# A change to a kernel

A Trainium2 kernel in raw Bass. Each change is traced through the code before it is run; then its result is given, and at the end why.

## The inputs

From the reference program:

~~~python
kernel_name = 'mk_decoder_postln_d1_seqx_r8_0e14db'
~~~

The reference program's inputs, by name, type and shape:

~~~text
x: float32 [32, 56, 128]
ctx_1024: float32 [32, 1500, 128]
L0_attn_w_attn: float32 [128, 384]
L0_attn_b_attn: float32 [384]
L0_attn_w_proj: float32 [128, 128]
L0_attn_b_proj: float32 [128]
L0_xattn_wq: float32 [128, 128]
L0_xattn_wk: float32 [128, 128]
L0_xattn_wv: float32 [128, 128]
L0_xattn_wo: float32 [128, 128]
L0_xattn_rel_bias: float32 [32, 16]
L0_ffn_w1_w: float32 [512, 128]
L0_ffn_w1_s: float32 [512]
L0_ffn_w2_w: float32 [512, 128]
L0_ffn_w2_s: float32 [512]
L0_ffn_h1_w: float32 [512, 512]
L0_ffn_h1_s: float32 [512]
L0_ffn_h2_w: float32 [512, 512]
L0_ffn_h2_s: float32 [512]
L0_ffn_w3_w: float32 [128, 512]
L0_ffn_w3_s: float32 [128]
~~~

## The kernel

This version passes the check below. Parts that the changes do not touch are left out, as marked.

~~~python
from contextlib import ExitStack
import numpy as np
import concourse.bass as bass
from concourse import mybir
F32 = mybir.dt.float32
BF16 = mybir.dt.bfloat16
ALU = mybir.AluOpType
ACT = mybir.ActivationFunctionType
AX = mybir.AxisListType
B, T, C, S = 32, 56, 128, 1500
H, DH = 16, 8
HID = 512
P = 128
EPS = 1e-5
TOK = B * T
GB = 8
NG = B // GB
GT = GB * T
TT = 2 * T
NTG = GT // TT
PAIRS = H // 2
SLOTS = 6
KRUNS = (3, 2, 1)
QPART = (0, 0, 0, 1, 1, 2)
ROWS = 2 * SLOTS * DH
C_ROW = ROWS
M_ROW = ROWS + 3
AUG = ROWS + 6
HT = H * T
HALF = HT // 2
ST = -(-S // P)
CH = 500
NCH = S // CH
RING = 3
BODY = 6
TRIPS = 4
NEAR = 146
URANGE = NEAR + T - 1
VG = 6
A_COLS, B_COLS = 3 * T, 2 * T
PIECES = 5
MASKED = -10000000000.0
LOWEST = -3.0e38
def st_rows(j):
# ... lines 45 to 144 stand in the diff
        s_s, s_sm, s_sub, s_e, s_p = (sem(n) for n in ("s", "sm", "sub", "e", "p"))
# ... lines 146 to 182 stand in the diff
                        pe.wait_ge(s_ke, g)
                        pe.wait_ge(s_ve, g)
                    xg = xt[:, g * GT:(g + 1) * GT]
                    nc.tensor.matmul(ps[:, 0, 0:GT], wqkv[:, 0:C], xg, start=True, stop=True).then_inc(s_q, 1)
                    nc.tensor.matmul(ps[:, 1, 0:GT], wqkv[:, C:2 * C], xg, start=True, stop=True).then_inc(s_k, 1)
                    for b in range(GB):
                        mm = nc.tensor.matmul(ps[0:T, 2 + b // 4, (b % 4) * C:(b % 4 + 1) * C],
                                              xt[:, g * GT + b * T:g * GT + (b + 1) * T], wqkv[:, 2 * C:3 * C],
                                              start=True, stop=True)
                    mm.then_inc(s_v, 1)
                if st == 1:
# ... lines 194 to 197 left out
                    for b in range(GB):
                        mm = nc.tensor.matmul(ps[0:T, 4, b * T:(b + 1) * T], qt[:, g, b * T:(b + 1) * T],
                                              kt[:, g, b * T:(b + 1) * T], start=True, stop=True)
                    mm.then_inc(s_s, 1)
                if st == 2:
# ... lines 203 to 208 stand in the diff
                if st == 3:
                    pe.wait_ge(s_pte, g + 1)
# ... lines 211 to 216 stand in the diff
                    mm.then_inc(s_o, 1)
                if st == 4:
                    pe.wait_ge(s_oe, g + 1)
                    if g:
                        pe.wait_ge(s_ye, g)
                    for i in range(NTG):
                        mm = nc.tensor.matmul(ps[0:TT, 7, i * C:(i + 1) * C], at[:, g, i * TT:(i + 1) * TT],
                                              wproj[:, :], start=True, stop=True)
                    mm.then_inc(s_y, 1)
                if st == 5:
# ... lines 227 to 230 left out
                    for i in range(NTG):
                        mm = nc.tensor.transpose(ps[:, 5, i * TT:(i + 1) * TT], m.x1[:, g * NTG + i, :],
                                                 m.ident[0:TT, 0:TT])
                    mm.then_inc(s_x1t, 1)
                if st == 6:
                    pe.wait_ge(s_x1e, g + 1)
                    pe.wait_ge(s_sm, NG)
                    if g:
                        pe.wait_ge(s_qr, g)
# ... lines 240 to 247 stand in the diff
                if st == 1:
                    act.wait_ge(s_sub, g + 1)
                    nc.scalar.activation(sc[:, g, :, :], sc[:, g, :, :], ACT.Exp).then_inc(s_e, 1)
                if st == 3:
                    act.wait_ge(s_o, g + 1)
                    nc.scalar.copy(at[:, g, :], ps[:, 6, 0:GT]).then_inc(s_oe, 1)
                if st == 4:
                    act.wait_ge(s_var, g + 1)
                    act.wait_ge(s_xb, 1)
                    nc.scalar.activation(sd[:, g, :], mv[:, g, :, 1], ACT.Sqrt, bias=eps[:, 0:1]).then_inc(s_sd, 1)
                if st == 5:
                    act.wait_ge(s_x1t, g + 1)
                    nc.scalar.copy(x1t[:, g, :], ps[:, 5, 0:GT]).then_inc(s_x1e, 1)
                if st == 6:
                    act.wait_ge(s_qx, g + 1)
                    nc.scalar.copy(qpart[:, 0, g * GT:(g + 1) * GT], ps[:, 4, 0:GT]).then_inc(s_q1, 1)
        @block.vector
        def _(dve):
            count = [0]
            def link(ins):
# ... lines 268 to 275 stand in the diff
                    dve.wait_ge(s_k, g + 1)
                    nc.vector.tensor_scalar(kt[:, g, :], ps[:, 1, 0:GT], bqk[:, 1:2], None, ALU.add).then_inc(s_ke, 1)
                    dve.wait_ge(s_v, g + 1)
                    nc.vector.tensor_tensor(v[:, g, :, :], ps[0:T, 2:4, :].rearrange("p a (b c) -> p (a b) c", b=4),
                                            bv[:, :].unsqueeze(1).broadcast_to([T, GB, C]), ALU.add).then_inc(s_ve, 1)
                if st == 1:
                    dve.wait_ge(s_s, g + 1)
                    nc.vector.scalar_tensor_tensor(
                        out=scg, in0=ps[0:T, 4, 0:GT].rearrange("p (b s) -> p b s", b=GB), scalar=float(C) ** -0.5,
                        in1=mask[:, :].unsqueeze(1).broadcast_to([T, GB, T]), op0=ALU.mult, op1=ALU.add).then_inc(s_sm, 1)
                    dve.wait_ge(s_sm, g + 1)
                    link(nc.vector.tensor_reduce(smx[:, g, :], scg, AX.X, ALU.max))
                    nc.vector.tensor_tensor(scg, scg, bc(smx), ALU.subtract).then_inc(s_sub, 1)
                if st == 2:
                    dve.wait_ge(s_e, g + 1)
                    link(nc.vector.tensor_reduce(ssum[:, g, :], scg, AX.X, ALU.add))
# ... lines 292 to 294 left out
                    nc.vector.tensor_copy(pt[:, g, :], ps[0:T, 5, 0:GT]).then_inc(s_pte, 1)
                if st == 4:
                    dve.wait_ge(s_y, g + 1)
                    dve.wait_ge(s_xb, 2)
                    nc.vector.tensor_tensor(res[:, g, :, :].rearrange("p i c -> p (i c)"), ps[0:TT, 7, :],
                                            res[:, g, :, :].rearrange("p i c -> p (i c)"),
                                            ALU.add).then_inc(s_ye, 1)
# ... lines 302 to 321 left out
def cross_attention_block(nc, d, m):
    with ExitStack() as ctx:
        sem = lambda n: ctx.enter_context(nc.semaphore("ca_" + n))
        sb = lambda n, sh, dt=F32: ctx.enter_context(nc.sbuf_tensor(n, sh, dt))
        wk, wv = sb("wk", [C, C]), sb("wv", [C, C])
        sel = sb("sel", [P, 2, P])
        ctxt = sb("ctxt", [C, RING, S])
        k_left, kpart = sb("k_left", [C, S]), sb("kpart", [C, 3, S], BF16)
# ... lines 330 to 336 left out
        pv_ps = ctx.enter_context(nc.psum_tensor("pv_ps", [P, 512], F32))
        misc = ctx.enter_context(nc.psum_tensor("misc", [P, 512], F32))
        s_w = sem("w")
        s_ctx = [sem(f"ctx{r}") for r in range(RING)]
        s_kw, s_q = [sem(f"kw{i}") for i in range(3)], [sem(f"q{r}") for r in range(RING)]
        s_kl = [sem(f"kl{r}") for r in range(RING)]
        s_md = [sem(f"md{r}") for r in range(2)]
        s_mx, s_st, s_kp, s_vp, s_nt, s_pv, s_dn = (sem(n) for n in ("mx", "st", "kp", "vp", "nt", "pv", "dn"))
        s_k1, s_kf, s_k2, s_ve, s_ex, s_xr, s_nr, s_dr = (
            sem(n) for n in ("k1", "kf", "k2", "ve", "ex", "xr", "nr", "dr"))
        s_kr, s_k3, s_np = sem("kr"), sem("k3"), sem("np")
        s_mr, s_nb, s_nm, s_rc, s_xh = (sem(n) for n in ("mr", "nb", "nm", "rc", "xh"))
        block = ctx.enter_context(nc.Block())
        def batch(g, u):
            return BODY * g + u
        def run(iteration):
            def whole(eng):
                for b in range(FIRST, 2):
                    iteration(0, b)
                with eng.Fori(0, TRIPS) as g:
                    for k in range(BODY):
                        iteration(g, 2 + k)
                for b in range(2 + BODY * TRIPS, B + 1):
                    iteration(0, b)
# ... lines 361 to 372 stand in the diff
                4: ("v", 0, 1), 5: ("v", 1, 1), 6: ("nmt", 0, 1), 7: ("v", 2, 1)}
        NM, K2, REC_A, REC_B, XH = M0 - 1, 6, 4, 5, 7
        def max_items(g, u, j):
            for i in range(2):
                lag, n = (1, 2 * (j + ST - M0) + i) if j < M0 else (2, 2 * (j - M0) + i)
                if live(g, u + lag):
# ... lines 379 to 385 stand in the diff
                user = misc_user(g, uu, jj)
                if user:
# ... lines 388 to 394 stand in the diff
                        pe.wait_ge(s_dr if kind == "den" else s_nr, n + 1)
                    return
        @block.tensor
        def _(pe):
            pe.wait_ge(s_w, 16 * 4)
            def scores(g, u, j):
                if j == 0:
                    pe.wait_ge(s_md[u % 2], filled(g, u, 2, 48))
                wait(pe, s_ex, batch(g, u) * ST + j - 1)
# ... lines 404 to 410 stand in the diff
                lag, n, c, p = item
# ... lines 412 to 418 stand in the diff
                                 start=True, stop=True).then_inc(s_mx, 1)
            def values_a(g, u, j):
                n = batch(g, u)
                wait(pe, s_ex, n * ST + j + 1)
                if j == 0:
                    wait(pe, s_xr, n)
                    wait(pe, s_ve, 3 * n + 3)
                K = st_rows(j)
                for q in range(4):
                    nc.tensor.matmul(pv_ps[32 * q:32 * q + 32, 0:A_COLS],
                                     m.vals[0:K, u % 2, j, 32 * q:32 * q + 32],
                                     e_sb[0:K, j % RING, q * A_COLS:(q + 1) * A_COLS],
                                     start=(j == 0), stop=(j == ST - 1), skip_group_check=True)
            def values_b(g, u, j):
                K = st_rows(j)
                for i in range(2):
                    q = i + 2 * (j % 2)
                    off = 4 * A_COLS + i * B_COLS
                    mm = nc.tensor.matmul(pv_ps[32 * q:32 * q + 32, A_COLS:A_COLS + B_COLS],
# ... lines 438 to 440 left out
                mm.then_inc(s_pv, 1)
# ... lines 442 to 483 left out
        def _(dve):
            def iteration(g, u):
                b = batch(g, u)
                for j in range(ST):
                    if j < 2 and live(g, u):
                        dve.wait_ge(s_st, b * ST + j + 1)
                        if j == 0:
                            t, near = st_ps[:, 0, :, 0:HALF], m.near_t0[:, :].rearrange("p (a c) -> p a c", a=2)
                        else:
                            t = st_ps[0:NEAR - P, 1, :, 0:HALF].rearrange("p a (h t) -> p a h t", t=T)
                            t = t[:, :, :, T - NEAR + P:T]
                            near = m.near_t1[:, :].rearrange("p (a h t) -> p a h t", a=2, t=T)
                            near = near[:, :, :, T - NEAR + P:T]
                        nc.vector.tensor_tensor(t, t, near, ALU.add).then_inc(s_nb, 1)
                    for lag, n, c, p in max_items(g, u, j):
                        dve.wait_ge(s_mx, (b + lag) * CHUNKS + n + 1)
                        r = (u + lag) % 2
                        ins = nc.vector.tensor_reduce(cmax[:, r, c, p:p + 1],
                                                      max_ps[0:TT, n % 2, (NEAR if c == 0 else 0):CH],
                                                      AX.X, ALU.max)
                        if c == 0:
                            ins = nc.vector.tensor_tensor_reduce(
                                out=near_out[:, n % 2, :], in0=max_ps[0:TT, n % 2, 0:NEAR], in1=m.near_nat[:, p, :],
                                scale=1.0, scalar=LOWEST, op0=ALU.add, op1=ALU.max, accum_out=cmax[:, r, NCH, p:p + 1])
                        ins.then_inc(s_mr, 1)
                    if j == NM and live(g, u + 1):
                        dve.wait_ge(s_mr, (b + 2) * CHUNKS)
                        wait(dve, s_nt, b + 1)
                        nc.vector.tensor_reduce(nmax[:, :], cmax[:, (u + 1) % 2, :, :].rearrange("q c p -> q p c"),
                                                AX.X, ALU.max, negate=True).then_inc(s_nm, 1)
                    if live(g, u - 1):
                        if j == REC_A:
                            dve.wait_ge(s_dr, b)
                            nc.vector.reciprocal(rec[:, 0:A_COLS], den[:, 0:A_COLS]).then_inc(s_rc, 1)
                        if j == REC_B:
                            nc.vector.reciprocal(rec[:, A_COLS:A_COLS + B_COLS],
                                                 den[:, A_COLS:A_COLS + B_COLS]).then_inc(s_rc, 1)
                        if j == XH:
                            dve.wait_ge(s_rc, 2 * b)
                            nc.vector.tensor_tensor(m.xh[:, :, bass.ds((b - 1) * T, T)],
                                                    x_sb[:, :].rearrange("p (i t) -> p i t", i=PIECES),
                                                    rec[:, :].rearrange("p (i t) -> p i t", i=PIECES),
                                                    ALU.mult).then_inc(s_xh, 1)
            run(iteration)(dve)
        @block.scalar
        def _(act):
            def v_copy(n, u, c):
                act.wait_ge(s_vp, 3 * n + c + 1)
                src = misc[:, :].rearrange("p (i n) -> p i n", i=4)
                dst = m.vals[:, u % 2, 4 * c:4 * c + 4, :]
                parts = ((P, 0, 4),) if c < 2 else ((P, 0, 3), (st_rows(ST - 1), 3, 4))
# ... lines 535 to 540 left out
                ins.then_inc(s_ve, 1)
            def iteration(g, u):
                b = batch(g, u)
                for j in range(ST):
                    if live(g, u):
# ... lines 546 to 549 left out
                        wait(act, s_pv, w - RING + 1)
                        K = st_rows(j)
                        nc.scalar.activation(e_sb[0:K, j % RING, :].rearrange("p (a c) -> p a c", a=2),
                                             st_ps[0:K, j % 2, :, 0:HALF], ACT.Exp).then_inc(s_ex, 1)
                    if j == 1 and live(g, u - 1):
                        act.wait_ge(s_pv, b * ST)
                        wait(act, s_xh, b - 1)
                        nc.scalar.copy(x_sb[:, :], pv_ps[:, 0:PIECES * T]).then_inc(s_xr, 1)
                    user = misc_user(g, u, j)
                    if user:
# ... lines 560 to 569 stand in the diff
                        if kind == "v":
                            v_copy(n, u + lag, part)
                        if kind == "den":
                            act.wait_ge(s_dn, n + 1)
                            nc.scalar.copy(den[:, :], misc[:, 0:PIECES * T]).then_inc(s_dr, 1)
                        if kind == "nmt":
                            act.wait_ge(s_nt, n + 1)
                            if live(g, u):
# ... lines 578 to 601 stand in the diff
                    nc.gpsimd.tensor_tensor(nm_left[:, :], nm_left[:, :], nmp[:, 0, :],
                                            ALU.subtract).then_inc(s_np, 1)
                    pool.wait_ge(s_np, done + 2)
# ... lines 605 to 621 stand in the diff
                for a in range(2):
                    sp.dma_start(m.qst[a * SLOTS * DH:(a + 1) * SLOTS * DH, u % RING, :, a * T:(a + 1) * T],
                                 d["qslots"][a, :, :, bass.ds(n * T, T)].rearrange(
# ... lines 625 to 671 stand in the diff
    KC = HID // P
    with ExitStack() as ctx:
        sem = lambda n: ctx.enter_context(nc.semaphore("ff_" + n))
        sb = lambda n, sh, dt=F32: ctx.enter_context(nc.sbuf_tensor(n, sh, dt))
        wo = sb("wo", [P, PIECES, C])
        w1, w2, w3 = sb("w1", [C, HID]), sb("w2", [C, HID]), sb("w3", [P, KC, C])
        h1, h2 = sb("h1", [P, KC, HID]), sb("h2", [P, KC, HID])
        scales, s3 = sb("scales", [P, 4, KC]), sb("s3", [TT, C])
        res, x2 = sb("f_res", [TT, NG, NTG, C]), sb("x2", [TT, NG, NTG, C])
        stats, mv = sb("f_stats", [TT, NG, NTG, 6]), sb("f_mv", [TT, NG, NTG, 2])
        sd, rstd, eps = sb("f_sd", [TT, NG, NTG]), sb("f_rstd", [TT, NG, NTG]), sb("f_eps", [TT, 1])
        x2t = sb("x2t", [C, NG, GT])
        gate, ha, hb = sb("gate", [P, 2, GT]), sb("ha", [P, KC, NG, GT]), sb("hb", [P, KC, NG, GT])
        y3, out = sb("y3", [TT, 2, NTG, C]), sb("out_sb", [TT, NG, NTG, C])
        ps = ctx.enter_context(nc.psum_tensor("ff_ps", [P, 8, 512], F32))
        s_ld, s_y, s_ye, s_var, s_sd, s_x2, s_t, s_te = (sem(n) for n in ("ld", "y", "ye", "var", "sd", "x2", "t", "te"))
        s_mm, s_g, s_u, s_h1, s_h2, s_y3, s_y3e = (sem(n) for n in ("mm", "g", "u", "h1", "h2", "y3", "y3e"))
        s_out, s_o, s_ch, s_eps = (sem(n) for n in ("out", "o", "ch", "eps"))
        block = ctx.enter_context(nc.Block())
        NLD = 16 * 11
# ... lines 692 to 704 left out
        def _(sp):
            sp.dma_start(wo[:, :, :], d["wo"]).then_inc(s_ld, 16)
            for dst, src in ((w1, "w1"), (w2, "w2")):
                sp.dma_start(dst[:, :], d[src]).then_inc(s_ld, 16)
            for dst, src in ((w3, "w3"), (h1, "h1"), (h2, "h2")):
                sp.dma_start(dst[:, :, :], d[src].rearrange("(k p) n -> p k n", p=P)).then_inc(s_ld, 16)
            for i in range(4):
                sp.dma_start(scales[:, i, :], d["scales"][i]).then_inc(s_ld, 16)
            sp.dma_start(s3[:, :], d["s3"].broadcast_to([TT, C])).then_inc(s_ld, 16)
            for g in range(NG):
                sp.wait_ge(s_o, g + 1)
                sp.dma_start(d["out"][g * GT:(g + 1) * GT, :].rearrange("(i p) c -> p i c", p=TT),
                             out[:, g, :, :]).then_inc(s_out, 16)
            sp.wait_ge(s_out, 16 * NG)
        @block.gpsimd
        def _(pool):
            nc.gpsimd.memset(eps[:, :], EPS).then_inc(s_eps, 1)
# ... lines 722 to 776 left out
        def _(act):
            act.wait_ge(s_ld, NLD)
            act.wait_ge(s_eps, 1)
            def deviation(g, last=0):
                act.wait_ge(s_var, last + g + 1)
                nc.scalar.activation(sd[:, g, :], mv[:, g, :, 1], ACT.Sqrt, bias=eps[:, 0:1]).then_inc(s_sd, 1)
            def transposed(g):
                act.wait_ge(s_t, g + 1)
                nc.scalar.copy(x2t[:, g, :], ps[:, 1, 0:GT]).then_inc(s_te, 1)
            deviation(0)
            transposed(0)
            for g in range(NG):
                if g + 1 < NG:
                    deviation(g + 1)
                for o in range(KC):
                    n = number["in", g, o, 0]
                    act.wait_ge(s_mm, n + 1)
                    if g * KC + o >= 2:
                        act.wait_ge(s_u, g * KC + o - 1)
                    nc.scalar.activation(gate[:, o % 2, :], ps[:, bank(n), 0:GT], ACT.Silu,
                                         scale=scales[:, 0, o:o + 1]).then_inc(s_g, 1)
                if g + 1 < NG:
                    transposed(g + 1)
            for kind, row, dst, s in (("h1", 2, hb, s_h1), ("h2", 3, ha, s_h2)):
                for g in range(NG):
                    for o in range(KC):
                        n = number[kind, g, o, 0]
                        act.wait_ge(s_mm, n + 1)
                        nc.scalar.activation(dst[:, o, g, :], ps[:, bank(n), 0:GT], ACT.Gelu,
                                             scale=scales[:, row, o:o + 1]).then_inc(s, 1)
            for g in range(NG):
                deviation(g, NG)
        @block.vector
        def _(dve):
# ... lines 811 to 828 left out
            def first(g):
                dve.wait_ge(s_y, g + 1)
                nc.vector.tensor_tensor(res[:, g, :, :].rearrange("p i c -> p (i c)"), ps[0:TT, 0, :],
                                        m.x1[:, g * NTG:(g + 1) * NTG, :].rearrange("p i c -> p (i c)"),
                                        ALU.add).then_inc(s_ye, 1)
                dve.wait_ge(s_ye, g + 1)
                norm(g, x2, s_x2)
            dve.wait_ge(s_ld, NLD)
            first(0)
            for g in range(NG):
                if g + 1 < NG:
                    first(g + 1)
                for o in range(KC):
# ... lines 842 to 844 left out
                    nc.vector.scalar_tensor_tensor(out=ha[:, o, g, :], in0=ps[:, bank(n), 0:GT],
                                                   scalar=scales[:, 1, o:o + 1], in1=gate[:, o % 2, :],
                                                   op0=ALU.mult, op1=ALU.mult).then_inc(s_u, 1)
            for g in range(NG):
                dve.wait_ge(s_y3, g + 1)
                nc.vector.tensor_tensor(y3[:, g % 2, :, :], ps[0:TT, g % 2, :].rearrange("p (i c) -> p i c", i=NTG),
                                        s3[:, :].unsqueeze(1).broadcast_to([TT, NTG, C]), ALU.mult).then_inc(s_y3e, 1)
                dve.wait_ge(s_y3e, g + 1)
                link(nc.vector.tensor_tensor(res[:, g, :, :], y3[:, g % 2, :, :], x2[:, g, :, :], ALU.add))
                norm(g, out, s_o, NG)
def build(nc, d):
    with ExitStack() as ctx:
        sb = lambda n, sh, dt=F32: ctx.enter_context(nc.sbuf_tensor(n, sh, dt))
        m = Shared()
        m.ident = sb("ident_sb", [P, P])
        m.x1 = sb("x1", [TT, NG * NTG, C])
        m.xh = sb("xh", [P, PIECES, TOK])
        with ExitStack() as inner:
            ib = lambda n, sh, dt=F32: inner.enter_context(nc.sbuf_tensor(n, sh, dt))
            m.near_nat = ib("near_nat", [TT, PAIRS, NEAR])
# ... lines 865 to 871 stand in the diff
def _bucket_start():
    return [1, 2, 3, 4, 5, 6, 7, 8, 12, 16, 23, 32, 46, 64, 91]
def _onehot():
    starts = _bucket_start()
    out = np.zeros((32, URANGE), np.float32)
    for u in range(URANGE):
# ... lines 878 to 899 left out
def kernel(x, ctx_1024, L0_attn_w_attn, L0_attn_b_attn, L0_attn_w_proj, L0_attn_b_proj, L0_xattn_wq, L0_xattn_wk,
# ... lines 901 to 904 left out
    x, ctx = np.asarray(x), np.asarray(ctx_1024)
    flat = x.reshape(TOK, C)
# ... lines 907 to 928 left out
    d["skew"] = nc.dram_tensor("skew", (H, T, URANGE), F32, kind="Internal").ap()
    d["qslots"] = nc.dram_tensor("qslots", (2, SLOTS, C // 2, TOK), BF16, kind="Internal").ap()
    d["kparts"] = nc.dram_tensor("kparts", (RING, 2, 3, C // 2, S), BF16, kind="Internal").ap()
# ... lines 932 to 934 left out
~~~

## The check

Each version is built for the chip and then run in the instruction-level simulator with its race detector on. The run must end, and the outputs must be finite and agree with the reference within bounds. A version can fail by a data race, a semaphore race, a deadlock, NaN or inf, wrong values, a read of memory that it has not written, or a refusal by the build. The simulator fills memory that was never written with NaN and refuses most reads of bytes that still belong to an earlier tile. The race detector takes semaphore waits and drains, with what follows from them, as order. Queue order serves between TensorE's matmuls and transposes, except in the row-tile case below; on another engine it does not order a compute instruction's write after an earlier compute instruction's read, whatever the distance. It also counts as data races, when nothing orders them, two engines on one PSUM bank and 32-partition quadrant, reads included; two matmuls from different row tiles of one tiling mode into one bank and quadrant; and two Pool instructions in which different Q7 cores both read or both write the same 16 partitions, the cores being counted from each operand's start partition. A wait on an engine's compute instruction covers its earlier compute instructions. Most reads of SBUF or PSUM bytes last written under another tensor's name are refused, padding included.

## Change 1, to the kernel above

~~~diff
--- before.py
+++ after.py
@@ -45,100 +45,39 @@
     return min(P, S - j * P)
 class Shared:
     pass
-def setup_block(nc, d, m):
-    with ExitStack() as ctx:
-        sem = lambda n: ctx.enter_context(nc.semaphore(n))
-        rel = ctx.enter_context(nc.sbuf_tensor("rel", [32, H], F32))
-        onehot = ctx.enter_context(nc.sbuf_tensor("onehot", [32, URANGE], F32))
-        u_sb = ctx.enter_context(nc.sbuf_tensor("u_sb", [H, URANGE], F32))
-        far = ctx.enter_context(nc.sbuf_tensor("far", [1, H], F32))
-        c_row = ctx.enter_context(nc.sbuf_tensor("c_row", [1, HT], F32))
-        c_rest = ctx.enter_context(nc.sbuf_tensor("c_rest", [1, HT], F32))
-        c_parts = ctx.enter_context(nc.sbuf_tensor("c_parts", [1, 3, HT], BF16))
-        u_ps = ctx.enter_context(nc.psum_tensor("u_ps", [H, 512], F32))
-        t_ps = ctx.enter_context(nc.psum_tensor("t_ps", [P, 2, 512], F32))
-        s_load, s_c, s_cd = sem("su_load"), sem("su_c"), sem("su_cd")
-        s_mem, s_u, s_ue = sem("su_mem"), sem("su_u"), sem("su_ue")
-        s_ud, s_un, s_t, s_te, s_kz = sem("su_ud"), sem("su_un"), sem("su_t"), sem("su_te"), sem("su_kz")
-        s_cr = sem("su_cr")
-        block = ctx.enter_context(nc.Block())
-        @block.sync
-        def _(sp):
-            sp.dma_start(rel[:, :], d["rel_bias"]).then_inc(s_load, 16)
-            sp.dma_start(onehot[:, :], d["onehot"]).then_inc(s_load, 16)
-            sp.dma_start(m.ident[:, :], d["ident"]).then_inc(s_load, 16)
-            sp.dma_start(far[:, :], d["rel_bias"][31:32, :]).then_inc(s_c, 16)
-            sp.wait_ge(s_ue, 1)
-            sp.dma_start(d["skew"], u_sb[:, :].unsqueeze(1).broadcast_to([H, T, URANGE])).then_inc(s_ud, 16)
-            sp.wait_ge(s_ud, 16)
-            flat = d["skew"].rearrange("(p a) t u -> a p (t u)", a=2)
-            for a in range(2):
-                src = flat[a][:, T - 1:T - 1 + T * (URANGE - 1)].rearrange("p (t u) -> t p u", t=T)
-                sp.dma_start(m.near_nat[a * T:(a + 1) * T, :, :], src[:, :, 0:NEAR]).then_inc(s_un, 16)
-            sp.wait_ge(s_mem, 1)
-            sp.wait_ge(s_cd, 3)
-            for r in range(RING):
-                sp.dma_start(m.qst[C_ROW:C_ROW + 3, r, :, :].rearrange("i p c -> i (p c)"),
-                             c_parts[:, :, :]).then_inc(s_kz, 16)
-            sp.wait_ge(s_kz, 16 * RING)
-        @block.gpsimd
-        def _(pool):
-            areas = [(m.qst[:, :, :, :], 0.0)] + [(m.kst[ROWS:P, r, :, :], 0.0) for r in range(RING)]
-            areas += [(m.kst[ROWS:AUG, r, :, :], 1.0) for r in range(RING)]
-            areas += [(m.vals[:, r, :, :], 1.0) for r in range(2)]
-            for n, (area, value) in enumerate(areas):
-                if n:
-                    pool.wait_ge(s_mem, n)
-                nc.gpsimd.memset(area, value).then_inc(s_mem, 1)
-        @block.tensor
-        def _(pe):
-            pe.wait_ge(s_load, 48)
-            nc.tensor.matmul(u_ps[:, 0:URANGE], rel[:, :], onehot[:, :], start=True, stop=True).then_inc(s_u, 1)
-            pe.wait_ge(s_un, 32)
-            for p in range(PAIRS):
-                if p:
-                    pe.wait_ge(s_te, p)
-                nc.tensor.transpose(t_ps[:, 0, 0:TT], m.near_nat[:, p, 0:P], m.ident[0:TT, 0:TT])
-                nc.tensor.transpose(t_ps[0:NEAR - P, 1, 0:TT], m.near_nat[:, p, P:NEAR],
-                                    m.ident[0:TT, 0:TT]).then_inc(s_t, 1)
-        @block.vector
-        def _(dve):
-            dve.wait_ge(s_c, 16)
-            nc.vector.tensor_copy(c_row[:, :].rearrange("o (h t) -> o h t", h=H),
-                                  far[:, :].unsqueeze(2).broadcast_to([1, H, T])).then_inc(s_cr, 1)
-            dve.wait_ge(s_cr, 1)
-            nc.vector.tensor_copy(c_parts[:, 0, :], c_row[:, :]).then_inc(s_cd, 1)
-            dve.wait_ge(s_cd, 1)
-            nc.vector.tensor_tensor(c_rest[:, :], c_row[:, :], c_parts[:, 0, :], ALU.subtract).then_inc(s_cr, 1)
-            dve.wait_ge(s_cr, 2)
-            nc.vector.tensor_copy(c_parts[:, 1, :], c_rest[:, :]).then_inc(s_cd, 1)
-            dve.wait_ge(s_cd, 2)
-            nc.vector.tensor_tensor(c_parts[:, 2, :], c_rest[:, :], c_parts[:, 1, :], ALU.subtract).then_inc(s_cd, 1)
-            dve.wait_ge(s_u, 1)
-            nc.vector.tensor_copy(u_sb[:, :], u_ps[:, 0:URANGE]).then_inc(s_ue, 1)
-            for p in range(PAIRS):
-                dve.wait_ge(s_t, p + 1)
-                nc.vector.tensor_copy(m.near_t0[:, p * TT:(p + 1) * TT], t_ps[:, 0, 0:TT])
-                nc.vector.tensor_copy(m.near_t1[:, p * TT:(p + 1) * TT],
-                                      t_ps[0:NEAR - P, 1, 0:TT]).then_inc(s_te, 1)
+def stack_k(sp, d, m, u, signal):
+    r = u % RING
+    for a in range(2):
+        row = a * SLOTS * DH
+        for parts in KRUNS:
+            sp.dma_start(m.kst[row:row + parts * DH, r, :, :],
+                         d["kparts"][r, a, 0:parts, :, :].rearrange("i (e p) s -> (i e) p s", e=DH)).then_inc(signal, 16)
+            row += parts * DH
 def self_attention_block(nc, d, m):
     with ExitStack() as ctx:
         sem = lambda n: ctx.enter_context(nc.semaphore("sa_" + n))
         sb = lambda n, sh, dt=F32: ctx.enter_context(nc.sbuf_tensor(n, sh, dt))
         xt = m.xh[:, 0, :]
-        qt, kt, x1t, qrest = (m.xh[:, i, :].rearrange("p (g n) -> p g n", g=NG) for i in (1, 2, 3, 4))
-        res = sb("res", [TT, NG, NTG, C])
+        qt, kt, at, qrest = (m.xh[:, i, :].rearrange("p (g n) -> p g n", g=NG) for i in (1, 2, 3, 4))
+        res = m.x1[:, :, :].rearrange("p (g i) c -> p g i c", g=NG)
         wqkv, wproj, wq = sb("wqkv", [C, 3 * C]), sb("wproj", [C, C]), sb("wq", [C, C])
         bqk, bv, bproj, mask = sb("bqk", [C, 2]), sb("bv", [T, C]), sb("bproj", [TT, C]), sb("mask", [T, T])
         v = sb("v", [T, NG, GB, C])
         sc = sb("sc", [T, NG, GB, T])
-        at = sb("at", [C, NG, GT])
+        x1t = qt
         pt = at[0:T, :, :]
         smx, ssum, srec = sb("smx", [T, NG, GB]), sb("ssum", [T, NG, GB]), sb("srec", [T, NG, GB])
         stats, mv = sb("stats", [TT, NG, NTG, 6]), sb("mv", [TT, NG, NTG, 2])
         sd, rstd = sb("sd", [TT, NG, NTG]), sb("rstd", [TT, NG, NTG])
         qpart = sb("qpart", [C, 3, TOK], BF16)
         eps = sb("eps", [TT, 1])
+        rel, onehot, u_sb = sb("rel", [32, H]), sb("onehot", [32, URANGE]), sb("u_sb", [H, URANGE])
+        far, far_left = sb("far", [1, H]), sb("far_left", [1, H])
+        far_part, c_parts = sb("far_part", [1, 3, H], BF16), sb("c_parts", [1, 3, HT], BF16)
+        ones = sb("ones", [AUG - ROWS, S], BF16)
+        flat = m.vals[:, :, :, :].rearrange("p a b c -> p (a b c)")
+        ctxt, k_left = [flat[:, i * S:(i + 1) * S] for i in range(2)], flat[:, 2 * S:3 * S]
+        wk, kpart = sb("wk0", [C, C]), sb("kpart0", [C, 3, S], BF16)
         ps = ctx.enter_context(nc.psum_tensor("sa_ps", [P, 8, 512], F32))
         s_ld, s_xn = sem("ld"), sem("xn")
         s_q, s_k, s_v, s_qe, s_ke, s_ve = (sem(n) for n in ("q", "k", "v", "qe", "ke", "ve"))
@@ -146,37 +85,112 @@
         s_pt, s_pte, s_o, s_oe, s_y, s_ye = (sem(n) for n in ("pt", "pte", "o", "oe", "y", "ye"))
         s_var, s_sd, s_x1, s_x1t, s_x1e = (sem(n) for n in ("var", "sd", "x1", "x1t", "x1e"))
         s_qx, s_q1, s_qr, s_q3, s_out, s_ch, s_xb = (sem(n) for n in ("qx", "q1", "qr", "q3", "out", "ch", "xb"))
+        s_ur, s_u, s_ue, s_ud, s_un, s_nt, s_nte = (sem(n) for n in ("ur", "u", "ue", "ud", "un", "nt", "nte"))
+        s_far, s_fp, s_fd, s_kz, s_mem, s_id = (sem(n) for n in ("far", "fp", "fd", "kz", "mem", "id"))
+        s_cx = [sem(f"cx{n}") for n in range(RING)]
+        s_wk, s_kp, s_kf, s_kr, s_kw, s_kl = (sem(n) for n in ("wk", "kp", "kf", "kr", "kw", "kl"))
         block = ctx.enter_context(nc.Block())
+        K_AT, K_BANK = {(0, 0): 0, (2, 0): 1, (3, 2): 2}, (6, 6, 2)
+        NEAR_AT = {(3, 3): 0, (3, 4): 1}
         tau_stages = [(tau - st, st) for tau in range(NG + 6) for st in range(7) if 0 <= tau - st < NG]
-        NLD = 16 * 8
+        NLD = 16 * 9
         @block.sync
         def _(sp):
+            sp.dma_start(rel[:, :], d["rel_bias"]).then_inc(s_ur, 16)
+            sp.dma_start(onehot[:, :], d["onehot"]).then_inc(s_ur, 16)
+            sp.dma_start(wk[:, :], d["wk"]).then_inc(s_wk, 16)
+            sp.dma_start(ctxt[0], d["ctxT"][0:C, :]).then_inc(s_cx[0], 16)
             for dst, src in ((wqkv, d["w_attn"]), (bqk, d["b_qk"]), (wproj, d["w_proj"]),
                              (wq, d["wq"]), (mask, d["mask"])):
                 sp.dma_start(dst[:, :], src).then_inc(s_ld, 16)
             sp.dma_start(xt, d["xT"]).then_inc(s_ld, 16)
             sp.dma_start(bv[:, :], d["b_v"].broadcast_to([T, C])).then_inc(s_ld, 16)
             sp.dma_start(bproj[:, :], d["b_proj"].broadcast_to([TT, C])).then_inc(s_ld, 16)
-            sp.dma_start(res[:, :, :, :].rearrange("p g i c -> p (g i) c"),
-                         d["x"].rearrange("(i p) c -> p i c", p=TT)).then_inc(s_xn, 16)
+            sp.dma_start(m.ident[:, :], d["ident"]).then_inc(s_ld, 16)
+            sp.dma_start(m.x1[:, :, :], d["x"].rearrange("(i p) c -> p i c", p=TT)).then_inc(s_xn, 16)
+            sp.dma_start(far[:, :], d["rel_bias"][31:32, :]).then_inc(s_far, 16)
+            sp.wait_ge(s_ue, 1)
+            sp.dma_start(d["skew"], u_sb[:, :].unsqueeze(1).broadcast_to([H, T, URANGE])).then_inc(s_ud, 16)
+            sp.dma_start(ctxt[1], d["ctxT"][C:2 * C, :]).then_inc(s_cx[1], 16)
+            sp.wait_ge(s_mem, 2)
+            sp.dma_start(m.kst[ROWS:AUG, :, :, :].rearrange("k r p s -> k (r p) s"),
+                         ones[:, :].unsqueeze(1).broadcast_to([AUG - ROWS, RING * PAIRS, S])).then_inc(s_kz, 16)
+            sp.wait_ge(s_fd, 4)
+            for r in range(RING):
+                sp.dma_start(m.qst[C_ROW:C_ROW + 3, r, :, :].rearrange("i p c -> i (p c)"),
+                             c_parts[:, :, :]).then_inc(s_kz, 16)
+            sp.wait_ge(s_ud, 16)
+            skewed = d["skew"].rearrange("(p a) t u -> a p (t u)", a=2)
+            for a in range(2):
+                src = skewed[a][:, T - 1:T - 1 + T * (URANGE - 1)].rearrange("p (t u) -> t p u", t=T)
+                sp.dma_start(m.near_nat[a * T:(a + 1) * T, :, :], src[:, :, 0:NEAR]).then_inc(s_un, 16)
+            for n in range(RING):
+                sp.wait_ge(s_kr, 3 * n + 3)
+                if n == 0:
+                    sp.dma_start(ctxt[0], d["ctxT"][2 * C:3 * C, :]).then_inc(s_cx[2], 16)
+                for i in range(3):
+                    sp.dma_start(d["kparts"][n, :, i, :, :], kpart[:, i, :]).then_inc(s_kw, 16)
+                sp.wait_ge(s_kw, 48 * (n + 1))
+                stack_k(sp, d, m, n, s_kl)
             for g in range(NG):
                 sp.wait_ge(s_q3, g + 1)
                 for slot, i in enumerate(QPART):
                     sp.dma_start(d["qslots"][:, slot, :, g * GT:(g + 1) * GT],
                                  qpart[:, i, g * GT:(g + 1) * GT]).then_inc(s_out, 16)
             sp.wait_ge(s_out, 16 * SLOTS * NG)
+            sp.wait_ge(s_kz, 16 * (1 + RING))
+            sp.wait_ge(s_kl, 96 * RING)
         @block.gpsimd
         def _(pool):
+            nc.gpsimd.memset(m.qst[:, :, :, :], 0.0).then_inc(s_mem, 1)
+            nc.gpsimd.memset(ones[:, :], 1.0).then_inc(s_mem, 1)
             nc.gpsimd.memset(eps[:, :], EPS).then_inc(s_xb, 1)
-            pool.wait_ge(s_ld, NLD)
-            pool.wait_ge(s_xn, 16)
-            xb = res[:, :, :, :].rearrange("p g i c -> p (g i) c")
-            nc.gpsimd.tensor_tensor(xb, xb, bproj[:, :].unsqueeze(1).broadcast_to([TT, NG * NTG, C]),
-                                    ALU.add).then_inc(s_xb, 1)
+            for n in range(RING):
+                pool.wait_ge(s_kf, 3 * n + 3)
+                nc.gpsimd.tensor_tensor(kpart[:, 1, :], k_left, kpart[:, 0, :], ALU.subtract).then_inc(s_kr, 1)
+                pool.wait_ge(s_kr, 3 * n + 1)
+                nc.gpsimd.tensor_tensor(k_left, k_left, kpart[:, 0, :], ALU.subtract).then_inc(s_kr, 1)
+                pool.wait_ge(s_kr, 3 * n + 2)
+                nc.gpsimd.tensor_tensor(kpart[:, 2, :], k_left, kpart[:, 1, :], ALU.subtract).then_inc(s_kr, 1)
+                if n == 0:
+                    pool.wait_ge(s_ld, NLD)
+                    pool.wait_ge(s_xn, 16)
+                    nc.gpsimd.tensor_tensor(m.x1[:, :, :], m.x1[:, :, :],
+                                            bproj[:, :].unsqueeze(1).broadcast_to([TT, NG * NTG, C]),
+                                            ALU.add).then_inc(s_xb, 1)
+                    pool.wait_ge(s_xb, 2)
+            pool.wait_ge(s_kr, 3 * RING)
+            nc.gpsimd.memset(m.vals[:, :, :, :], 1.0).then_inc(s_mem, 1)
         @block.tensor
         def _(pe):
-            pe.wait_ge(s_ld, NLD)
+            pe.wait_ge(s_ur, 32)
+            nc.tensor.matmul(ps[0:H, 5, 0:URANGE], rel[:, :], onehot[:, :], start=True, stop=True).then_inc(s_u, 1)
+            pe.wait_ge(s_wk, 16)
             for g, st in tau_stages:
+                if (g, st) in K_AT:
+                    n = K_AT[g, st]
+                    pe.wait_ge(s_cx[n], 16)
+                    if K_BANK[n] == 2:
+                        pe.wait_ge(s_ve, NG)
+                    for c in range(NCH):
+                        if 3 * n + c >= 2:
+                            pe.wait_ge(s_kf, 3 * n + c - 1)
+                        nc.tensor.matmul(ps[:, K_BANK[n] + c % 2, 0:CH], wk[:, :], ctxt[n % 2][:, c * CH:(c + 1) * CH],
+                                         start=True, stop=True).then_inc(s_kp, 1)
+                if (g, st) == (0, 0):
+                    pe.wait_ge(s_ld, NLD)
+                if (g, st) in NEAR_AT:
+                    i = NEAR_AT[g, st]
+                    pe.wait_ge(s_un, 32)
+                    pe.wait_ge(s_kf, 3 * RING)
+                    if i:
+                        pe.wait_ge(s_nte, 2 * i)
+                    for p in range(4):
+                        cols = slice(p * TT, (p + 1) * TT)
+                        nc.tensor.transpose(ps[:, 2, cols], m.near_nat[:, 4 * i + p, 0:P], m.ident[0:TT, 0:TT])
+                        mm = nc.tensor.transpose(ps[0:NEAR - P, 3, cols], m.near_nat[:, 4 * i + p, P:NEAR],
+                                                 m.ident[0:TT, 0:TT])
+                    mm.then_inc(s_nt, 1)
                 if st == 0:
                     if g:
                         pe.wait_ge(s_qe, g)
@@ -203,6 +217,8 @@
                     pe.wait_ge(s_p, g + 1)
                     if g:
                         pe.wait_ge(s_pte, g)
+                    else:
+                        pe.wait_ge(s_ue, 1)
                     for b in range(GB):
                         mm = nc.tensor.transpose(ps[0:T, 5, b * T:(b + 1) * T], sc[:, g, b, :], m.ident[0:T, 0:T])
                     mm.then_inc(s_pt, 1)
@@ -211,6 +227,8 @@
                     pe.wait_ge(s_ve, g + 1)
                     if g:
                         pe.wait_ge(s_oe, g)
+                    else:
+                        pe.wait_ge(s_kf, 6)
                     for b in range(GB):
                         mm = nc.tensor.matmul(ps[:, 6, b * T:(b + 1) * T], v[:, g, b, :],
                                               pt[:, g, b * T:(b + 1) * T], start=True, stop=True)
@@ -240,8 +258,19 @@
                     nc.tensor.matmul(ps[:, 4, 0:GT], wq[:, :], x1t[:, g, :], start=True, stop=True).then_inc(s_qx, 1)
         @block.scalar
         def _(act):
-            act.wait_ge(s_ld, NLD)
             for g, st in tau_stages:
+                if (g, st) in K_AT:
+                    n = K_AT[g, st]
+                    if n:
+                        act.wait_ge(s_kw, 48 * n)
+                        act.wait_ge(s_kr, 3 * n)
+                    for c in range(NCH):
+                        act.wait_ge(s_kp, 3 * n + c + 1)
+                        cols, src = slice(c * CH, (c + 1) * CH), ps[:, K_BANK[n] + c % 2, 0:CH]
+                        nc.scalar.copy(kpart[:, 0, cols], src)
+                        nc.scalar.copy(k_left[:, cols], src).then_inc(s_kf, 1)
+                if (g, st) == (0, 0):
+                    act.wait_ge(s_ld, NLD)
                 if st == 0:
                     act.wait_ge(s_q, g + 1)
                     nc.scalar.activation(qt[:, g, :], ps[:, 0, 0:GT], ACT.Identity, bias=bqk[:, 0:1]).then_inc(s_qe, 1)
@@ -268,8 +297,30 @@
                 count[0] += 1
                 ins.then_inc(s_ch, 1)
                 dve.wait_ge(s_ch, count[0])
+            dve.wait_ge(s_u, 1)
+            nc.vector.tensor_copy(u_sb[:, :], ps[0:H, 5, 0:URANGE]).then_inc(s_ue, 1)
             dve.wait_ge(s_ld, NLD)
             for g, st in tau_stages:
+                if (g, st) == (0, 1):
+                    dve.wait_ge(s_far, 16)
+                    nc.vector.tensor_copy(far_part[:, 0, :], far[:, :]).then_inc(s_fp, 1)
+                    dve.wait_ge(s_fp, 1)
+                    nc.vector.tensor_tensor(far_left[:, :], far[:, :], far_part[:, 0, :], ALU.subtract).then_inc(s_fp, 1)
+                    dve.wait_ge(s_fp, 2)
+                    nc.vector.tensor_copy(far_part[:, 1, :], far_left[:, :]).then_inc(s_fp, 1)
+                    dve.wait_ge(s_fp, 3)
+                    nc.vector.tensor_tensor(far_part[:, 2, :], far_left[:, :], far_part[:, 1, :],
+                                            ALU.subtract).then_inc(s_fd, 1)
+                    dve.wait_ge(s_fd, 1)
+                    for i in range(3):
+                        nc.vector.tensor_copy(c_parts[:, i, :].rearrange("o (h t) -> o h t", h=H),
+                                              far_part[:, i, :].unsqueeze(2).broadcast_to([1, H, T])).then_inc(s_fd, 1)
+                if (g, st) in NEAR_AT:
+                    i = NEAR_AT[g, st]
+                    cols = slice(i * 4 * TT, (i + 1) * 4 * TT)
+                    dve.wait_ge(s_nt, i + 1)
+                    nc.vector.tensor_copy(m.near_t0[:, cols], ps[:, 2, 0:4 * TT]).then_inc(s_nte, 1)
+                    nc.vector.tensor_copy(m.near_t1[:, cols], ps[0:NEAR - P, 3, 0:4 * TT]).then_inc(s_nte, 1)
                 scg = sc[:, g, :, :]
                 bc = lambda a: a[:, g, :].unsqueeze(2).broadcast_to([T, GB, T])
                 if st == 0:
@@ -361,12 +412,14 @@
             return whole
         def filled(g, n, ring, step):
             return BODY // ring * step * g + step * (n // ring + 1)
+        def later(g, n):
+            return not isinstance(g, int) or RING <= n < B
         def wait(eng, s, v):
             if not isinstance(v, int) or v > 0:
                 eng.wait_ge(s, v)
         def live(g, n):
             return not isinstance(g, int) or 0 <= n < B
-        FIRST = -3
+        FIRST = -2
         M0 = 6
         CHUNKS = PAIRS * NCH
         MISC = {0: ("k", 0, 3), 1: ("k", 1, 3), 2: ("k", 2, 3), 3: ("den", 0, -1),
@@ -379,7 +432,7 @@
                     yield lag, n, n // PAIRS, n % PAIRS
         def misc_user(g, u, j):
             user = MISC.get(j)
-            return user if user and live(g, u + user[2]) else None
+            return user if user and (later if user[0] == "k" else live)(g, u + user[2]) else None
         def misc_free(pe, g, u, j):
             for back in range(1, 4 * ST):
                 uu, jj = u + (j - back) // ST, (j - back) % ST
@@ -388,7 +441,7 @@
                     kind, part, lag = user
                     n = batch(g, uu + lag)
                     if kind == "k":
-                        pe.wait_ge(s_kf, 3 * n + part + 1)
+                        pe.wait_ge(s_kf, 3 * (n - RING) + part + 1)
                     elif kind == "v":
                         pe.wait_ge(s_ve, 3 * n + part + 1)
                     else:
@@ -404,7 +457,8 @@
                 K = st_rows(j)
                 for p in range(PAIRS):
                     mm = nc.tensor.matmul(st_ps[0:K, j % 2, p // 4, (p % 4) * TT:(p % 4 + 1) * TT],
-                                          m.kst[:, u % RING, p, j * P:j * P + K], m.qst[:, u % RING, p, :],
+                                          m.kst[0:AUG, u % RING, p, j * P:j * P + K],
+                                          m.qst[0:AUG, u % RING, p, :],
                                           start=True, stop=True)
                 mm.then_inc(s_st, 1)
             def max_chunk(g, u, item):
@@ -412,7 +466,8 @@
                 r = (u + lag) % RING
                 if n == 0:
                     pe.wait_ge(s_q[r], filled(g, u + lag, RING, 32))
-                    pe.wait_ge(s_kl[r], filled(g, u + lag, RING, 96))
+                    if later(g, u + lag):
+                        pe.wait_ge(s_kl[r], filled(g, u + lag - RING, RING, 96))
                 wait(pe, s_mr, batch(g, u + lag) * CHUNKS + n - 1)
                 nc.tensor.matmul(max_ps[0:TT, n % 2, 0:CH], m.qst[0:M_ROW, r, p, :],
                                  m.kst[0:M_ROW, r, p, c * CH:(c + 1) * CH],
@@ -560,10 +615,10 @@
                         kind, part, lag = user
                         n = batch(g, u + lag)
                         if kind == "k":
-                            act.wait_ge(s_kp, 3 * n + part + 1)
+                            act.wait_ge(s_kp, 3 * (n - RING) + part + 1)
                             if part == 0:
-                                wait(act, s_kw[0], 16 * n)
-                                wait(act, s_k3, n)
+                                wait(act, s_kw[0], 16 * (n - RING))
+                                wait(act, s_k3, n - RING)
                             cols = slice(part * CH, (part + 1) * CH)
                             nc.scalar.copy(kpart[:, 0, cols], misc[:, 0:CH]).then_inc(s_k1, 1)
                             nc.scalar.copy(k_left[:, cols], misc[:, 0:CH]).then_inc(s_kf, 1)
@@ -578,24 +633,24 @@
                                 act.wait_ge(s_md[u % 2], filled(g, u, 2, 48))
                             nc.scalar.copy(nmp[:, 0, :], misc[0:PAIRS, 0:TT])
                             nc.scalar.copy(nm_left[:, :], misc[0:PAIRS, 0:TT]).then_inc(s_nr, 1)
-                    if j == K2 and live(g, u + 3):
-                        act.wait_ge(s_kr, b + 4)
-                        wait(act, s_kw[1], 16 * (b + 3))
+                    if j == K2 and later(g, u + 3):
+                        act.wait_ge(s_kr, b + 1)
+                        wait(act, s_kw[1], 16 * b)
                         nc.scalar.copy(kpart[:, 1, :], k_left[:, :]).then_inc(s_k2, 1)
             run(iteration)(act)
         @block.gpsimd
         def _(pool):
             def iteration(g, u):
                 b = batch(g, u)
-                if live(g, u + 3):
-                    pool.wait_ge(s_kf, 3 * (b + 3) + 3)
+                if later(g, u + 3):
+                    pool.wait_ge(s_kf, 3 * (b + 1))
                     nc.gpsimd.tensor_tensor(k_left[:, :], k_left[:, :], kpart[:, 0, :],
                                             ALU.subtract).then_inc(s_kr, 1)
                 if live(g, u + 1):
                     done = 3 * (b + 1)
                     pool.wait_ge(s_nr, b + 2)
-                    if live(g, u + 3):
-                        pool.wait_ge(s_kr, b + 4)
+                    if later(g, u + 3):
+                        pool.wait_ge(s_kr, b + 1)
                     nc.gpsimd.tensor_tensor(nmp[:, 1, :], nm_left[:, :], nmp[:, 0, :],
                                             ALU.subtract).then_inc(s_np, 1)
                     pool.wait_ge(s_np, done + 1)
@@ -605,17 +660,15 @@
                     nc.gpsimd.tensor_tensor(nmp[:, 2, :], nm_left[:, :], nmp[:, 1, :],
                                             ALU.subtract).then_inc(s_np, 1)
                     pool.wait_ge(s_np, done + 3)
-                if live(g, u + 3):
-                    pool.wait_ge(s_k2, b + 4)
-                    wait(pool, s_kw[2], 16 * (b + 3))
+                if later(g, u + 3):
+                    pool.wait_ge(s_k2, b + 1)
+                    wait(pool, s_kw[2], 16 * b)
                     nc.gpsimd.tensor_tensor(kpart[:, 2, :], k_left[:, :], kpart[:, 1, :],
                                             ALU.subtract).then_inc(s_k3, 1)
-                    pool.wait_ge(s_k3, b + 4)
+                    pool.wait_ge(s_k3, b + 1)
             run(iteration)(pool)
         @block.sync
         def _(sp):
-            def value(v):
-                return v if isinstance(v, int) else sp.snap(sp.to_reg(v))
             def load_ctx(n, u):
                 sp.dma_start(ctxt[:, u % RING, :], d["ctxT"][bass.ds(n * C, C), :]).then_inc(s_ctx[u % RING], 16)
             def load_q(n, u):
@@ -625,47 +678,40 @@
                                      "i (e p) t -> (i e) p t", e=DH)).then_inc(s_q[u % RING], 16)
             def store_k(u, i):
                 sp.dma_start(d["kparts"][u % RING, :, i, :, :], kpart[:, i, :]).then_inc(s_kw[i], 16)
-            def load_k(u):
-                r = u % RING
-                for a in range(2):
-                    row = a * SLOTS * DH
-                    for parts in KRUNS:
-                        sp.dma_start(m.kst[row:row + parts * DH, r, :, :],
-                                     d["kparts"][r, a, 0:parts, :, :].rearrange(
-                                         "i (e p) s -> (i e) p s", e=DH)).then_inc(s_kl[r], 16)
-                        row += parts * DH
             def iteration(g, u):
                 b = batch(g, u)
                 if live(g, u + 2):
                     if live(g, u - 1):
                         sp.wait_ge(s_st, b * ST)
                     load_q(b + 2, u + 2)
+                if later(g, u + 2):
                     for i in range(3):
-                        sp.wait_ge(s_kw[i], 16 * (b + 3))
-                    load_k(u + 2)
-                if live(g, u + 3):
-                    sp.wait_ge(s_k1, 3 * (b + 4))
+                        sp.wait_ge(s_kw[i], 16 * b)
+                    stack_k(sp, d, m, u + 2, s_kl[(u + 2) % RING])
+                if later(g, u + 3):
+                    sp.wait_ge(s_k1, 3 * (b + 1))
                     store_k(u + 3, 0)
                 if live(g, u + 4):
                     if live(g, u + 1):
                         sp.wait_ge(s_vp, 3 * (b + 2))
                     load_ctx(b + 4, u + 4)
-                if live(g, u + 3):
-                    sp.wait_ge(s_k2, b + 4)
+                if later(g, u + 3):
+                    sp.wait_ge(s_k2, b + 1)
                     store_k(u + 3, 1)
                 if live(g, u + 1):
                     sp.wait_ge(s_np, 3 * (b + 2))
                     for i in range(3):
                         sp.dma_start(m.qst[M_ROW + i:M_ROW + i + 1, (u + 1) % RING, :, :],
                                      nmp[:, i, :]).then_inc(s_md[(u + 1) % 2], 16)
-                if live(g, u + 3):
-                    sp.wait_ge(s_k3, b + 4)
+                if later(g, u + 3):
+                    sp.wait_ge(s_k3, b + 1)
                     store_k(u + 3, 2)
             for dst, src in ((wk, d["wk"]), (wv, d["wv"])):
                 sp.dma_start(dst[:, :], src).then_inc(s_w, 16)
             for i in range(2):
                 sp.dma_start(sel[:, i, :], d["sel"][i]).then_inc(s_w, 16)
-            load_ctx(0, 0)
+            for n in range(2):
+                load_ctx(n, n)
             run(iteration)(sp)
             sp.wait_ge(s_xh, B)
 def ffn_block(nc, d, m):
@@ -865,7 +911,6 @@
             m.near_t0, m.near_t1 = ib("near_t0", [P, HT]), ib("near_t1", [NEAR - P, HT])
             m.kst, m.qst = ib("kst", [P, RING, PAIRS, S], BF16), ib("qst", [P, RING, PAIRS, TT], BF16)
             m.vals = ib("vals", [P, 2, ST, 32 * VG])
-            setup_block(nc, d, m)
             self_attention_block(nc, d, m)
             cross_attention_block(nc, d, m)
         ffn_block(nc, d, m)
~~~

### Trace

1. Hunks in order.
- `setup_block` goes; `stack_k` arrives.
- In `self_attention_block`, `res` becomes a view of `m.x1`, `at` takes slice 3 of `m.xh`, and `x1t` takes `qt`. New tensors: `rel`, `onehot`, `u_sb`, `far*`, `c_parts`, `ones`, `wk0`, `kpart0`; `ctxt` and `k_left` are views of `m.vals`. New semaphores and `K_AT`, `NEAR_AT`.
- Sync, Pool, PE, ACT and DVE queues gain the K projection of batches 0 to 2, the near tables, and the constant rows.
- The cross block gains `later`, `FIRST = -2`, counts shifted by `RING`, operands cut to `0:AUG`, and two initial `load_ctx`.
- `build` drops the `setup_block` call.

2. Space, since SBUF grows.
- Shared: 512 + 8192 + 35840 + 4672 + 3584 + 3584 + 72000 + 5376 + 18432 = 152192 bytes.
- Kept self tensors: 1536 + 512 + 512 + 8 + 512 + 512 + 224 + 16384 + 7168 + 384 + 384 + 128 + 128 + 10752 + 4 = 39148.
- New: 64 + 804 + 804 + 128 + 96 + 5376 + 3000 + 512 + 9000 = 19784.
- Total 211124. The Trainium skill's SBUF page gives about 208 KiB usable, leaving about 1,700 bytes. Rounding each tensor up to 32 bytes adds under 200. It fits, narrowly. PSUM stays at eight banks of `ps`.
- `m.vals` holds 2·12·192 = 4608 floats; three views of 1500 need 4500.

3. Load counts. `s_ld`: five in the loop, then xt, bv, bproj, ident: nine, matching `16 * 9`. `s_ur` 32 for two, `s_un` 32 for two, `s_kz` 16·4 for ones plus three `c_parts`, `s_kl` 96·3 for eighteen DMAs. Each shared semaphore is waited at its full total; `s_kw` is waited at 48(n+1) before the next three stores are issued. Each `s_cx` has one DMA.

4. K chunks on PE, index x = 3n+c. n=0: chunk 0 to bank 6, 1 to bank 7, 2 to bank 6 after `s_kf` 1. n=1 at (2,0): chunk 3 returns to bank 6 and waits only `s_kf` 2, yet chunk 2 also sat in bank 6. Is its evacuation ordered? At (1,0) PE already did `pe.wait_ge(s_qe, g)` with g=1; ACT issues that activation after its n=0 copies, so the wait covers them. Chunk 4, bank 7, waits 3; chunk 5, bank 6, waits 4.
 n=2 at (3,2) uses banks 2, 3, 2 after `s_ve` 4, when V of all four groups has been read; chunk 8 waits `s_kf` 7, chunk 6's copy.

5. Other tenants of those banks. Bank 6 at (0,3) waits `s_kf` 6; bank 7 at (0,4) follows on the same queue. Bank 5 holds the `u_sb` product, and (0,2) waits `s_ue` 1. Near transposes at (3,3) wait `s_kf` 9, fill 448 columns of banks 2 and 3, and the second set waits `s_nte` 2. All PE rewrites thus follow the readers.

6. `kpart0` and `k_left` reuse. ACT for n waits `s_kw` 48n and `s_kr` 3n, so earlier stores have landed and Pool's reads are over. Pool waits `s_kf` 3n+3, then steps `s_kr` 3n+1, 3n+2, 3n+3, with waits between its own dependent operations. All operands start at partition 0, so each Q7 core stays on its own partitions. Values: part 1 rounds k−part0; k_left becomes k−part0; part 2 is that minus part 1. This is the three-way split the cross block makes.

7. `ctxt[0]` is reloaded after `s_kr` 3, which follows `s_kf` 3 and so PE's reads. The last `memset(m.vals, 1.0)` follows `s_kf` 9 and `s_kr` 9, so no reader of the views remains, and the bytes carry one tensor name.

8. Deadlock? Sync blocks at `s_fd` 4, set by DVE at (0,1). DVE gets there needing `far`, issued earlier, and PE's (0,0) and (1,0). PE (2,0) stops at chunk 5 for `s_kf` 4; ACT needs `s_kw` 48 and `s_kr` 3. Those need Sync past `s_fd`, and DVE's far work precedes its `s_s` wait. PE has already issued (0,1). No cycle. For n=2 ACT needs `s_kw` 96, fed by n=1 at tau 2, and PE waits `s_cx[2]`, issued after `s_kr` 3. No cycle there either.

9. Aliases. `x1t[:, g]` overwrites `qt[:, g]` after `s_x1t` g+1, which covers the scores matmuls of the group. `res` on `m.x1`: the DMA, then the Pool add, then DVE after `s_xb` 2. The normalisation, lines 302 to 321, is left out; with one region in and out, an elementwise write after `s_sd` comes after the statistics. Nothing printed breaks it.

10. Constant rows. `qst` zero and `ones` precede Sync's `s_mem` 2. `kst` rows 96 to 101 come from `ones`, rows 0 to 95 from `stack_k` (24+16+8 per half). Rows 102 to 127 are never written now; are they read? Scores use `0:AUG`, maxima `0:M_ROW`. No reader. `c_parts` splits per head, then repeats over T: same numbers.

11. Cross counts. Iteration b makes K of batch b+3. At b=0: `s_kp` 1..3, `s_kf` 3, `s_kr` 1, `s_k2` 1, `s_k3` 1, all agreeing with b+1 or 3(b+1). At b=1 Sync waits `s_kw[i]` 16 and stacks batch 3 into slot 0, after `s_st` 12, batch 0's scores. Max for batch 3 waits `s_kl[0]` 96: `filled` with 3−3=0 gives 96. In the loop g=0, u=2, batch 5 needs b=2: `s_kw` 32 for batches 3 and 4 before stacking 4. At the tail, b=28 makes batch 31; b=29 stacks it with 16·29, stores for batches 3 to 31: 29.

12. Start of the pipeline. `FIRST = -2` drops the iteration that projected K of batch 0 and loaded context 1. `load_ctx(n, n)` for n 0, 1 replaces the latter; iteration −2 loads context 2. Does V of batch 0, at iteration −1, still wait for `s_ctx[0]`? Formerly K of batch 0 would have read `ctxt` first, so a wait tied to K alone, or to `u + 3`, would now be missing. That PE code, lines 442 to 483, is left out, so it cannot be decided. `misc_free` at iteration 0, j=0 looks back to V part 2 of batch 0: `s_ve` 3, correct.

13. The printed lines show no fault. The riskiest printed access, chunk 3 into bank 6, is closed by `pe.wait_ge(s_qe, g)`. The open risk is an unordered read of `ctxt` by batch 0's V matmul, which would be a data race; the space margin comes second. Forecast: it should pass.

Verdict before the run: it passes the check (chance of passing: 66 in 100).

### Result

The version passed the check.

## Why change 1 passed

A near version failed with a semaphore race:

~~~text
SemaphoreRace: SP (I-69) increments semaphore 144:sa_cx from 16 to 32 and is not ordered after PE (I-179)'s wait for it >= 16, which can be met by SP (I-55) (incremented it to 16) and also by this update: on hardware the wait may pass after either.
~~~

From that version to this one (the hunks that bear on the fault; 3 others are left out):

~~~diff
--- before.py
+++ after.py
@@ -88,5 +88,6 @@
         s_ur, s_u, s_ue, s_ud, s_un, s_nt, s_nte = (sem(n) for n in ("ur", "u", "ue", "ud", "un", "nt", "nte"))
         s_far, s_fp, s_fd, s_kz, s_mem, s_id = (sem(n) for n in ("far", "fp", "fd", "kz", "mem", "id"))
-        s_cx, s_wk, s_kp, s_kf, s_kr, s_kw, s_kl = (sem(n) for n in ("cx", "wk", "kp", "kf", "kr", "kw", "kl"))
+        s_cx = [sem(f"cx{n}") for n in range(RING)]
+        s_wk, s_kp, s_kf, s_kr, s_kw, s_kl = (sem(n) for n in ("wk", "kp", "kf", "kr", "kw", "kl"))
         block = ctx.enter_context(nc.Block())
         K_AT, K_BANK = {(0, 0): 0, (2, 0): 1, (3, 2): 2}, (6, 6, 2)
@@ -99,5 +100,5 @@
             sp.dma_start(onehot[:, :], d["onehot"]).then_inc(s_ur, 16)
             sp.dma_start(wk[:, :], d["wk"]).then_inc(s_wk, 16)
-            sp.dma_start(ctxt[0], d["ctxT"][0:C, :]).then_inc(s_cx, 16)
+            sp.dma_start(ctxt[0], d["ctxT"][0:C, :]).then_inc(s_cx[0], 16)
             for dst, src in ((wqkv, d["w_attn"]), (bqk, d["b_qk"]), (wproj, d["w_proj"]),
                              (wq, d["wq"]), (mask, d["mask"])):
@@ -111,5 +112,5 @@
             sp.wait_ge(s_ue, 1)
             sp.dma_start(d["skew"], u_sb[:, :].unsqueeze(1).broadcast_to([H, T, URANGE])).then_inc(s_ud, 16)
-            sp.dma_start(ctxt[1], d["ctxT"][C:2 * C, :]).then_inc(s_cx, 16)
+            sp.dma_start(ctxt[1], d["ctxT"][C:2 * C, :]).then_inc(s_cx[1], 16)
             sp.wait_ge(s_mem, 2)
             sp.dma_start(m.kst[ROWS:AUG, :, :, :].rearrange("k r p s -> k (r p) s"),
@@ -127,5 +128,5 @@
                 sp.wait_ge(s_kr, 3 * n + 3)
                 if n == 0:
-                    sp.dma_start(ctxt[0], d["ctxT"][2 * C:3 * C, :]).then_inc(s_cx, 16)
+                    sp.dma_start(ctxt[0], d["ctxT"][2 * C:3 * C, :]).then_inc(s_cx[2], 16)
                 for i in range(3):
                     sp.dma_start(d["kparts"][n, :, i, :, :], kpart[:, i, :]).then_inc(s_kw, 16)
@@ -169,5 +170,5 @@
                 if (g, st) in K_AT:
                     n = K_AT[g, st]
-                    pe.wait_ge(s_cx, 16 * (n + 1))
+                    pe.wait_ge(s_cx[n], 16)
                     if K_BANK[n] == 2:
                         pe.wait_ge(s_ve, NG)
~~~

The easiest break is the context load. SP issues `ctxt[0]`, later `ctxt[1]`, and PE must know which has landed. SP reaches the second load after `sp.wait_ge(s_ue, 1)`. That follows DVE's `u_sb` copy and PE's `u_ps`-style matmul into bank 5, which PE issues before its context wait. Nothing therefore puts the second load after PE's wait, or after the first load's increments.

The near version gave all three loads one `s_cx` and waited `16 * (n + 1)`. The message says SP I-69 takes `sa_cx` from 16 to 32 and is not ordered after PE I-179's wait for 16. I-55 and I-69 are likely the `ctxt[0]` and `ctxt[1]` loads. The rule: an increment that a wait does not count must be ordered after the wait or after the increments that the wait counts. The Trainium skill's DMA page gives the chip's reason: up to 16 engines each add 1, so two DMAs in flight on one semaphore can fill the count before the first has fully landed. The `ctxt[0]` matmuls could then read stale data in partitions that have not landed yet (not run on a chip).

Here `s_cx = [sem(f"cx{n}") for n in range(RING)]` and `pe.wait_ge(s_cx[n], 16)` give each load its own count. The third load also follows `sp.wait_ge(s_kr, 3 * n + 3)`, so the shared buffer is free.

The trace in hindsight. The forecast was right. Step 3 decided it with "Each `s_cx` has one DMA", though it stated no rule, and step 13 ranked chunk 3 in bank 6 as riskier.

Step 8 has one false clause: of `s_kw` 48 and `s_kr` 3 it says "Those need Sync past `s_fd`". Only `s_kw` 48 does; `s_kr` 3 comes from Pool after `s_kf` 3. The no-cycle finding stands.

Recounted and correct: 211124 bytes with about 1,700 to spare, `s_kf` 2, 3, 4 for chunks 3 to 5, and 29 stores at the tail. Steps 9 and 12 rested on left-out lines. In the simulator the pass settles the `x1`/`res` aliasing, V of batch 0 after `FIRST = -2`, and the narrow space margin at build.

To carry over. When a change adds several DMA loads counted on one semaphore and a wait takes less than their full total, check whether a later load is ordered after the wait for an earlier one or after that earlier one's increments; if neither, give each load in flight its own semaphore, as here, or wait for the full total.
